# A change to a kernel

A Trainium2 kernel in raw Bass. Each change is traced through the code before it is run; then its result is given, and at the end why.

## The inputs

From the reference program:

~~~python
kernel_name = 'mk_decoder_postln_d2_seqx_r8_3d9e60'
~~~

The reference program's inputs, by name, type and shape:

~~~text
x: float32 [4, 256, 256]
ctx_2048: float32 [4, 256, 256]
L0_attn_Wq: float32 [256, 2048]
L0_attn_Wk: float32 [256, 2048]
L0_attn_Wv: float32 [256, 2048]
L0_attn_Wo: float32 [2048, 256]
L0_xattn_decay: float32 [1, 16, 1]
L0_ffn_norm_w: float32 [256]
L0_ffn_gate_w: float32 [32, 256]
L0_ffn_w13: float32 [32, 256, 256]
L0_ffn_w2: float32 [32, 128, 256]
L0_ffn_shared_gate_w: float32 [256, 128]
L0_ffn_shared_up_w: float32 [256, 128]
L0_ffn_shared_down_w: float32 [128, 256]
L1_attn_w_q: float32 [256, 2048]
L1_attn_w_kv: float32 [256, 1024]
L1_attn_w_dense: float32 [2048, 256]
L1_xattn_Wi: float32 [768, 16]
L1_xattn_bi: float32 [16]
L1_xattn_Wf: float32 [768, 16]
L1_xattn_bf: float32 [16]
L1_xattn_ln_scale: float32 [256]
L1_ffn_gate_weight: float32 [64, 256]
L1_ffn_inv_mapping: int32 [8, 8]
L1_ffn_mask_up_W: float32 [8, 256, 8]
L1_ffn_gate_W: float32 [8, 176, 256]
L1_ffn_gate_qa: float32 [8, 8, 8, 256]
L1_ffn_gate_qb: float32 [8, 8, 176, 8]
L1_ffn_gate_scale: float32 [8, 176]
L1_ffn_up_W: float32 [8, 176, 256]
L1_ffn_up_qa: float32 [8, 8, 8, 256]
L1_ffn_up_qb: float32 [8, 8, 176, 8]
L1_ffn_up_scale: float32 [8, 176]
L1_ffn_down_W: float32 [8, 256, 176]
L1_ffn_down_qa: float32 [8, 8, 8, 176]
L1_ffn_down_qb: float32 [8, 8, 256, 8]
L1_ffn_down_scale: float32 [8, 256]
L1_ffn_sh_gate_W: float32 [352, 256]
L1_ffn_sh_up_W: float32 [352, 256]
L1_ffn_sh_down_W: float32 [256, 352]
~~~

## The kernel

This version passes the check below. Parts that the changes do not touch are left out, as marked.

~~~python
from contextlib import ExitStack
import concourse.bass as bass
from concourse import mybir
import numpy as np
P = 128
B, S, D = 4, 256, 256
T = B * S
NT = T // P
DC = D // P
QT = S // P
HALF = T // 2
H, HD = 16, 128
# ... lines 13 to 22 left out
AX = mybir.AxisListType.X
# ... lines 24 to 33 left out
    def sb(self, name, shape, dt=F32):
        return self.stack.enter_context(self.nc.sbuf_tensor(name, shape, dt))
    def at(self, name, shape, address, dt=F32):
        return self.nc.alloc_sbuf_tensor_at(name, shape, dt, offset=address)
    def ps(self, name, shape, dt=F32):
        return self.stack.enter_context(self.nc.psum_tensor(name, shape, dt))
    def sem(self, name):
        if not self.sems:
            self.stack.callback(self.clear)
        self.sems.append(self.nc.alloc_semaphore(name=name))
        return self.sems[-1]
# ... lines 45 to 50 left out
        for sem in self.sems:
# ... lines 52 to 57 left out
    for _ in range(times):
# ... lines 59 to 246 left out
class MaskedAttend(Attend):
# ... lines 248 to 264 left out
    def maxima(self, dve, n, b):
# ... lines 266 to 268 left out
        for i, cells in enumerate((slice(0, P), slice(P, P + S))):
            done = dve.tensor_tensor_reduce(self.probs[:, b, cells], self.score_ps[:, r, cells], self.k.mask_bf[:, cells],
                                            -1.0, 3e38, ALU.add, ALU.min, self.nmax[:, b, i:i + 1])
        done.then_inc(self.maxed, 1)
# ... lines 273 to 278 left out
def layer0_attention(nc, k, I):
    with ExitStack() as stack:
# ... lines 281 to 291 left out
        at = MaskedAttend(m, k, "a0", k.y)
        squared = m.sem("a0_squared")
        x_high, x_low = m.sem("a0_x_high"), m.sem("a0_x_low")
# ... lines 295 to 312 left out
        with nc.Block() as block:
            @block.sync
            def _(sp):
# ... lines 316 to 331 left out
                rows = SLOTS // P // ZERO_DMAS
                for h in range(3, H):
# ... lines 334 to 337 left out
                    if i < ZERO_DMAS:
                        sp.dma_start(k.slots[i * P * rows:(i + 1) * P * rows, :].rearrange("(p r) d -> p (r d)", p=P),
                                     k.zeros[:, None, :].to_broadcast([P, rows * D // k.zeros.shape[1],
                                                                       k.zeros.shape[1]])).then_inc(k.zeroed, 16)
            @block.tensor
            def _(pe):
                def project(h, pair, par, c):
# ... lines 345 to 352 left out
                    if h == 0:
                        pe.wait_ge(x_low, DC * (half + 1))
# ... lines 355 to 366 left out
                    else:
                        tokens = slice(half * HALF, (half + 1) * HALF)
# ... lines 369 to 403 left out
            def _(dve):
# ... lines 405 to 416 left out
                dve.memset(k.zeros[:, :], 0.0).then_inc(k.zeros_ready, 1)
                dve.memset(k.minus_half[:, :], -0.5)
                for half in range(2):
                    tokens = slice(half * HALF, (half + 1) * HALF)
                    for kc in range(DC):
                        dve.wait_ge(x_high, DC * half + kc + 1)
                        dve.tensor_tensor(x_l[:, kc, tokens], k.xT[:, kc, tokens], x_h[:, kc, tokens], ALU.subtract
                                          ).then_inc(x_low, 1)
# ... lines 425 to 490 left out
            def _(act):
# ... lines 492 to 502 left out
                for half in range(2):
                    tokens = slice(half * HALF, (half + 1) * HALF)
                    act.wait_ge(k.x_in[half], 16 * DC)
                    for kc in range(DC):
                        act.activation(x_h[:, kc, tokens], k.xT[:, kc, tokens], ACT.Copy).then_inc(x_high, 1)
# ... lines 508 to 532 left out
SLOTS = E0 * CAP
ZERO_DMAS = 4
# ... lines 535 to 816 left out
def layer0_experts(nc, k, I):
    RING = 4
    with ExitStack() as stack:
        m = Memory(nc, stack)
        rows = m.sb("e_rows", [P, RING, 2, D])
# ... lines 822 to 884 left out
            def _(pool):
                def cut_low(e, r):
                    pool.wait_ge(w_high, e + 1)
                    pool.tensor_tensor(w13_p.l[:, r], w13[:, r], w13_p.h[:, r], ALU.subtract).then_inc(w_low, 1)
                with pool.Fori(0, E0 // RING) as rnd:
                    for r in range(RING):
                        cut_low(RING * rnd + r, r)
# ... lines 892 to 939 left out
            def _(act):
                def keep_rows(e, r):
                    act.wait_ge(turned, e + 1)
                    at_least(act, up_done, e - 1)
                    act.activation(rowsT.h[:, r % 2, :], turn_ps[:, r % 2, :], ACT.Copy).then_inc(rowsT_high, 1)
                def cut_high(e, r, rnd):
                    act.wait_ge(w_in[r], 16 * (rnd + 1))
                    at_least(act, up_done, e - RING + 1)
                    act.activation(w13_p.h[:, r], w13[:, r], ACT.Copy).then_inc(w_high, 1)
                cut_high(0, 0, 0)
                keep_rows(0, 0)
                cut_high(1, 1, 0)
                def emit(rnd, first, last):
                    for r in range(RING):
                        e = RING * rnd + r
                        if not (last and r == RING - 1):
                            keep_rows(e + 1, (r + 1) % RING)
                        if not (last and r >= RING - 2):
                            cut_high(e + 2, (r + 2) % RING, rnd + (r >= RING - 2))
                        act.wait_ge(up_done, e + 1)
                        at_least(act, act_done, e - 1)
                        act.activation(silu[:, r % 2, :], up_ps[:, r % 2, 0:CAP], ACT.Silu).then_inc(silu_done, 1)
                rounds(act, emit, beside=layer1_prefetch)
            @block.vector
            def _(dve):
                def keep_out(e, r, rnd):
                    dve.wait_ge(down_done, e + 1)
                    at_least(dve, stored[r], 16 * rnd)
                    dve.tensor_copy(out[:, r, :, :].rearrange("p s d -> p (s d)"), down_ps[:, r % 2, :]
                                    ).then_inc(out_kept, 1)
                def rows_low(e, r):
                    dve.wait_ge(rowsT_high, e + 1)
                    dve.tensor_tensor(rowsT.l[:, r % 2, :], turn_ps[:, r % 2, :], rowsT.h[:, r % 2, :], ALU.subtract
                                      ).then_inc(rowsT_low, 1)
                rows_low(0, 0)
                def emit(rnd, first, last):
                    for r in range(RING):
                        e = RING * rnd + r
                        if not (last and r == RING - 1):
                            rows_low(e + 1, (r + 1) % RING)
                        dve.wait_ge(silu_done, e + 1)
                        at_least(dve, down_done, e - 1)
                        dve.tensor_tensor(actT[:, r % 2, :], silu[:, r % 2, :], up_ps[:, r % 2, CAP:2 * CAP], ALU.mult
                                          ).then_inc(act_done, 1)
                        if not (first and r == 0):
                            keep_out(e - 1, (r - 1) % RING, rnd - (r == 0))
                rounds(dve, emit, peeled=2)
                keep_out(E0 - 1, RING - 1, E0 // RING - 1)
def norm_tail(block, k, ln, turn_ps, turned, extra_pe=None, pe_after=None, act_after=None, act_first=None):
# ... lines 989 to 991 left out
    def _(act):
        if act_first:
            act_first(act)
        for t in range(NT + LAG + 1):
            if t < NT:
                ln.squares(act, t)
            u = t - LAG - 1
            if u >= 0:
                act.wait_ge(turned, u + 1)
                act.activation(k.xT[:, :, u * P:(u + 1) * P],
                               turn_ps[:, u % 2, 0:D].rearrange("p (c s) -> p c s", c=DC), ACT.Copy
                               ).then_inc(k.xT_ready, 1)
                if act_after and u:
                    act_after(act, u - 1)
        if act_after:
            act_after(act, NT - 1)
    @block.tensor
    def _(pe):
        if extra_pe:
            extra_pe(pe)
        for t in range(NT):
            pe.wait_ge(ln.normed, t + 1)
            if t >= 2:
                pe.wait_ge(k.xT_ready, base + t - 1)
            for c in range(DC):
                last = pe.transpose(turn_ps[:, t % 2, c * P:(c + 1) * P], k.x[:, t, c * P:(c + 1) * P], k.ident[:, :])
            last.then_inc(turned, 1)
            if pe_after and t:
                pe.wait_ge(k.xT_ready, base + t)
                pe_after(pe, t - 1)
        if pe_after:
            pe.wait_ge(k.xT_ready, base + NT)
            pe_after(pe, NT - 1)
# ... lines 1025 to 1035 left out
def layer1_attention(nc, k, I):
    UNITS = B * H
    STEPS = 2 * H
    with ExitStack() as stack:
# ... lines 1040 to 1042 left out
        w_p, x_p = Parts(m, "a1_w", [P, 2, DC, HD]), k.c_p
# ... lines 1044 to 1046 left out
        at = MaskedAttend(m, k, "a1", k.h)
        fetched = k.fetched
        part = m.sem("a1_part")
        w_in = [m.sem("a1_w_in0"), m.sem("a1_w_in1")]
        w_high, w_low = m.sem("a1_w_high"), m.sem("a1_w_low")
        x_low = m.sem("a1_x_low")
# ... lines 1053 to 1055 left out
        EARLY = 4
        first = [("x", 0), ("v", 0), ("x", 1), ("v", 1), ("kb", (0, 0)), ("qb", (0, 0)), ("qb", (1, 0)),
# ... lines 1058 to 1072 left out
        def got(t, j):
            row = TOP0 * t + j
# ... lines 1075 to 1082 left out
        with nc.Block() as block:
            @block.sync
            def _(sp):
                for step in range(STEPS):
                    at_least(sp, w_low, step - 1)
                    head = step % H
                    sp.dma_start(w[:, step % 2], I["L1_attn_w_q"][:, head * HD:(head + 1) * HD
                                                                  ].rearrange("(c p) d -> p c d", p=P)
                                 ).then_inc(w_in[step % 2], 16)
                    if step == 6:
                        layer1_loads(sp, k, I)
                    if step == 20:
                        sp.wait_ge(job_kept, number["k", 7] + 1)
                        sp.dma_start(k.spread_w, I["spread"]).then_inc(k.spread_in, 16)
                sp.wait_ge(at.turned, UNITS)
                sp.dma_start(k.c_tok[:, :, :], I["ctx_2048"].rearrange("b (t p) d -> p (b t) d", p=P)
                             ).then_inc(k.ctx1_in, 16)
# ... lines 1100 to 1137 left out
            def _(pe):
                def job(kind, which):
# ... lines 1140 to 1160 left out
                    elif kind == "qb":
                        step, b = which
                        pe.wait_ge(w_low, step + 1)
                        pe.wait_ge(x_low, 2 * b + 2)
# ... lines 1165 to 1173 left out
                    else:
                        half = which // H
                        pe.wait_ge(w_low, which + 1)
                        pe.wait_ge(x_low, 4 * half + 4)
# ... lines 1178 to 1205 left out
            def _(dve):
                parts = [0]
                def add(t):
                    dve.wait_ge(fetched[t], TOP0 * 16)
                    for j in range(TOP0 - 1):
                        dve.scalar_tensor_tensor(k.y[:, t, :], got(t, j), k.weight[:, t, j:j + 1], k.y[:, t, :],
                                                 ALU.mult, ALU.add).then_inc(part, 1)
                        parts[0] += 1
                        dve.wait_ge(part, parts[0])
# ... lines 1215 to 1221 left out
                def low(t):
                    cells = slice(t * P, (t + 1) * P)
                    dve.wait_ge(job_kept, number["x", t] + 1)
                    dve.tensor_tensor(x_p.l[:, :, cells], k.xT[:, :, cells], x_p.h[:, :, cells], ALU.subtract
                                      ).then_inc(x_low, 1)
# ... lines 1227 to 1260 left out
            def _(act):
                def keep(kind, which):
# ... lines 1263 to 1265 left out
                    if kind == "x":
# ... lines 1267 to 1269 left out
                        done = act.activation(x_p.h[:, :, cells], both, ACT.Copy)
                    elif kind == "v":
                        done = act.activation(v[:, which, :], from_, ACT.Copy)
                    elif kind == "kb":
                        g, b = which
                        done = act.activation(kT[:, g, b * S:(b + 1) * S], from_[:, 0:S], ACT.Copy)
                    elif kind == "qb":
                        step, b = which
                        done = act.activation(q[:, 2 * b + step, :], from_[:, 0:S], ACT.Copy, scale=HD ** -0.5)
                    elif kind == "k":
                        half, g = divmod(which, GROUPS)
                        done = act.activation(kT[:, g, half * HALF:(half + 1) * HALF], from_, ACT.Copy)
                    else:
                        r = 2 * (which % 2)
                        done = act.activation(q[:, r:r + 2, :].rearrange("p t d -> p (t d)"), from_, ACT.Copy,
                                              scale=HD ** -0.5)
                    done.then_inc(job_kept, 1)
# ... lines 1287 to 1320 left out
def layer1_project(nc, k, I):
# ... lines 1322 to 1324 left out
    with ExitStack() as stack:
# ... lines 1326 to 1332 left out
        rounded = m.at("p1_rounded", [P, H, T], k.ctxT_at, F32R)
        projected = m.sem("p1_projected")
        c_high, c_low = m.sem("p1_c_high"), m.sem("p1_c_low")
# ... lines 1336 to 1340 left out
        def tokens(t):
            return slice(t * P, (t + 1) * P)
        def heads_w(i):
            return slice(i * HEADS_W, (i + 1) * HEADS_W)
        def heads_c(i):
            return slice(i * HEADS_C, (i + 1) * HEADS_C)
        def high_of(t, heads):
            return first_h[:, heads, :] if t == 1 else rounded[:, heads, tokens(t - 2)]
        def low_of(t, heads):
            return rounded[:, heads, tokens(t)]
        with nc.Block() as block:
            @block.tensor
            def _(pe):
                def turn(t):
                    pe.wait_ge(ln.normed, t + 1)
                    if t >= 2:
                        pe.wait_ge(k.xT_ready, base + t - 1)
                    for c in range(DC):
                        last = pe.transpose(turn_ps[:, t % 2, c * P:(c + 1) * P], k.x[:, t, c * P:(c + 1) * P],
                                            k.ident[:, :])
                    last.then_inc(turned, 1)
                pe.wait_ge(k.wo1_in, 16)
                for h in range(H):
                    last = pe.matmul(y_ps[:, 0, 0:D], k.ctxT[:, h, tokens(0)], k.wo[:, h, :], start=h == 0,
                                     stop=h == H - 1)
                last.then_inc(projected, 1)
                for t in range(1, NT):
                    at_least(pe, ln.summed, t - 1)
                    for h in range(H):
                        if h % HEADS_C == 0:
                            pe.wait_ge(low, CUTS * (t - 1) + h // HEADS_C + 1)
                        if t == 1 and h % HEADS_W == 0:
                            pe.wait_ge(wo_low, h // HEADS_W + 1)
                        last = product(pe, y_ps[:, t % 2, 0:D], (high_of(t, h), low_of(t, h)),
                                       (wo_h[:, h, :], wo_l[:, h, :]), h == 0, h == H - 1)
                    last.then_inc(projected, 1)
                    turn(t - 1)
                turn(NT - 1)
            @block.vector
            def _(dve):
                def cut_low(t, i):
                    dve.wait_ge(high, CUTS * (t - 1) + i + 1)
                    dve.tensor_tensor(low_of(t, heads_c(i)), k.ctxT[:, heads_c(i), tokens(t)], high_of(t, heads_c(i)),
                                      ALU.subtract).then_inc(low, 1)
                for what, i in CUT_ORDER:
                    if what == "c":
                        cut_low(1, i)
                        continue
                    dve.wait_ge(wo_high, i + 1)
                    dve.tensor_tensor(wo_l[:, heads_w(i), :], k.wo[:, heads_w(i), :], wo_h[:, heads_w(i), :],
                                      ALU.subtract).then_inc(wo_low, 1)
                for t in range(NT):
                    dve.wait_ge(projected, t + 1)
                    dve.scalar_tensor_tensor(ln.t[:, t, :], y_ps[:, t % 2, 0:D], 1.0, k.x[:, t, :], ALU.mult,
                                             ALU.add, accum_out=ln.sum[:, t:t + 1]).then_inc(ln.summed, 1)
                    ln.mean(dve, t)
                    if t + 2 < NT:
                        cut_low(t + 2, 0)
                    ln.apply(dve, t)
                    if t + 2 < NT:
                        cut_low(t + 2, 1)
                    if t in (2, 4):
# ... lines 1403 to 1408 stand in the diff
                    ln.power(pool, t)
            @block.scalar
            def _(act):
                def cut_high(t, i):
                    if t >= 2:
                        act.wait_ge(projected, t - 1)
                    act.activation(high_of(t, heads_c(i)), k.ctxT[:, heads_c(i), tokens(t)], ACT.Copy).then_inc(high, 1)
                def keep_turned(t):
                    act.wait_ge(turned, t + 1)
                    act.activation(k.xT[:, :, tokens(t)], turn_ps[:, t % 2, 0:D].rearrange("p (c s) -> p c s", c=DC),
                                   ACT.Copy).then_inc(k.xT_ready, 1)
                act.wait_ge(k.wo1_in, 16)
                for what, i in CUT_ORDER:
                    if what == "c":
                        cut_high(1, i)
                    else:
                        act.activation(wo_h[:, heads_w(i), :], k.wo[:, heads_w(i), :], ACT.Copy).then_inc(wo_high, 1)
                for t in range(NT):
                    if t + 2 < NT:
                        cut_high(t + 2, 0)
                    ln.squares(act, t)
                    if t + 2 < NT:
# ... lines 1431 to 1437 stand in the diff
                        act.activation(k.c_p.h[:, t // 2, :], k.cT[:, t // 2, :], ACT.Copy).then_inc(c_high, 1)
                    if t:
# ... lines 1440 to 1445 stand in the diff
ROWS = P // B
GROUP = P // VW
# ... lines 1448 to 1455 stand in the diff
        i_ps, f_ps = m.ps("g_i_ps", [P, 512]), m.ps("g_f_ps", [P, 512])
        turn_ps = m.ps("g_turn_ps", [P, 512])
        f, mag, e, ln1, logf, F, g, M, mm, nm, least = (m.sb(f"g_{n}", [P, S]) for n in
                                                        ("f", "mag", "e", "ln1", "logf", "F", "g", "M", "m", "nm",
                                                         "least"))
        nM, left, left2 = (m.sb(f"g_{n}", [P, CAUSAL]) for n in ("nM", "left", "left2"))
# ... lines 1462 to 1469 stand in the diff
        step = m.sem("g_step")
        f_biased = m.sem("g_f_biased")
        mag_done = m.sem("g_mag_done")
# ... lines 1473 to 1475 left out
        nM_done = m.sem("g_nM_done")
# ... lines 1477 to 1480 left out
        v_zero = m.sem("g_v_zero")
        w_joined = m.sem("g_w_joined")
        with nc.Block() as block:
            @block.tensor
            def _(pe):
                pe.wait_ge(k.ctx1_in, k.ctx1_loads)
                pe.wait_ge(k.xT_ready, k.xT_count)
                for n, (ps, w) in enumerate(((f_ps, k.w_f), (i_ps, k.w_i))):
                    for c in range(2 * DC):
                        if c == DC:
                            pe.wait_ge(w_joined, n + 1)
                        moving = k.xT if c < DC else k.cT
                        for b in range(B):
                            last = pe.matmul(ps[b * ROWS:(b + 1) * ROWS, 0:S], w[:, c, :],
# ... lines 1495 to 1510 stand in the diff
                    pe.wait_ge(done, 1)
                    for s in range(QT):
                        last = pe.transpose(turn_ps[:, n * S + s * P:n * S + (s + 1) * P], rows[:, s * P:(s + 1) * P],
# ... lines 1514 to 1516 left out
            def _(act):
                act.wait_ge(k.spread_in, 16)
                act.wait_ge(k.xT_ready, k.xT_count)
                for c in range(DC):
                    act.activation(x_p.h[:, c, :], k.xT[:, c, :], ACT.Copy).then_inc(x_high, 1)
                act.wait_ge(gates, 1)
                act.activation(f[:, :], f_ps[:, 0:S], ACT.Identity, bias=k.b_f[:, 0:1]).then_inc(f_biased, 1)
                act.activation(mag[:, :], f_ps[:, 0:S], ACT.Abs, bias=k.b_f[:, 0:1]).then_inc(mag_done, 1)
                act.wait_ge(mag_done, 1)
                act.activation(e[:, :], mag[:, :], ACT.Exp, scale=-1.0).then_inc(e_done, 1)
                act.wait_ge(e_done, 1)
                act.activation(ln1[:, :], e[:, :], ACT.Ln, bias=1.0).then_inc(ln_done, 1)
                for n in BY_ACT:
                    act.wait_ge(stacked, n + 1)
                    act.activation(stack_of(k, n), st_ps[:, n % 4, :], ACT.Copy
                                   ).then_inc(kept_a, 1)
                act.wait_ge(nm_done, 1)
                act.activation(least[:, :], nm[:, :], ACT.Exp).then_inc(least_done, 1)
            @block.vector
            def _(dve):
# ... lines 1537 to 1545 left out
                for c in range(DC):
                    dve.wait_ge(x_high, c + 1)
                    dve.tensor_tensor(x_p.l[:, c, :], k.xT[:, c, :], x_p.h[:, c, :], ALU.subtract).then_inc(x_low, 1)
# ... lines 1549 to 1561 left out
                with nc.allow_low_precision("the rest goes to the next part"):
                    chain(dve.tensor_copy(parts[:, 0, :], nM[:, :]))
                    chain(dve.tensor_tensor(left[:, :], nM[:, :], parts[:, 0, :], ALU.subtract))
                    chain(dve.tensor_copy(parts[:, 1, :], left[:, :]))
                    chain(dve.tensor_tensor(left2[:, :], left[:, :], parts[:, 1, :], ALU.subtract))
                    dve.tensor_copy(parts[:, 2, :], left2[:, :]).then_inc(nM_done, 1)
                chain(dve.tensor_tensor(mm[:, :], F[:, :], M[:, :], ALU.add))
                dve.tensor_scalar(nm[:, :], mm[:, :], -1.0, 88.0, ALU.mult, ALU.min).then_inc(nm_done, 1)
                for n in BY_DVE:
                    dve.wait_ge(stacked, n + 1)
                    dve.tensor_copy(stack_of(k, n), st_ps[:, n % 4, :]
                                    ).then_inc(kept_v, 1)
                dve.wait_ge(turned, 2)
# ... lines 1575 to 1595 stand in the diff
        self.k = k
        self.raw = k.cT[:, 0, :].rearrange("p (q h w) -> p q h w", q=QT, h=LH)
        self.hv, hc0, self.sq, self.hs = (k.y[:, 2 * i:2 * i + 2, :].rearrange("p q (h w) -> p q h w", h=LH)
                                          for i in range(4))
        self.hc = [hc0, k.cT[:, 1, 2 * D:4 * D].rearrange("p (q h w) -> p q h w", q=QT, h=LH)]
        self.norm, self.normed, self.rnorm = (m.sb(f"hn_{n}", [P, QT, LH]) for n in ("norm", "normed", "rnorm"))
# ... lines 1602 to 1609 left out
    def wide(self, a):
        return self.by_head(a)[:, :, :, None].to_broadcast([P, QT, LH, LW])
# ... lines 1612 to 1617 left out
    def do(self, dve, b, i):
        k = self.k
        heads = slice(ROWS * b, ROWS * b + LH)
        hc, var, rstd = self.hc[b % 2], self.var[:, b % 2, :], self.rstd[:, b % 2, :]
        at_least(dve, self.step, self.steps)
        if i == 0:
            dve.wait_ge(self.raw_kept, GROUPS_B * (b + 1))
            done = dve.scalar_tensor_tensor(self.rnorm[:, :, :], self.raw[:, :, :, LW], -1.0, self.raw[:, :, :, LW],
                                            ALU.mult, ALU.max)
        elif i == 1:
            done = dve.tensor_tensor(self.norm[:, :, :], self.rnorm[:, :, :], k.least[:, :, heads], ALU.max)
        elif i == 2:
            done = dve.tensor_scalar(self.normed[:, :, :], self.norm[:, :, :], 1e-6, None, ALU.add)
        elif i == 3:
            done = dve.reciprocal(self.rnorm[:, :, :], self.normed[:, :, :])
        elif i == 4:
            dve.tensor_tensor(self.hv, self.raw[:, :, :, 0:LW],
                              self.rnorm[:, :, :, None].to_broadcast([P, QT, LH, LW]), ALU.mult
                              ).then_inc(self.h_read, 1)
            dve.wait_ge(self.h_read, b + 1)
            done = dve.tensor_reduce(self.by_head(self.hsum), self.hv, AX, ALU.add)
        elif i == 5:
            done = dve.tensor_scalar(self.nmu[:, :], self.hsum[:, :], -1.0 / LW, None, ALU.mult)
        elif i == 6:
            done = dve.tensor_tensor(hc, self.hv, self.wide(self.nmu), ALU.add)
        elif i == 7:
            done = dve.tensor_tensor(self.sq, hc, hc, ALU.mult)
        elif i == 8:
            done = dve.tensor_reduce(self.by_head(self.ssq), self.sq, AX, ALU.add)
        elif i == 9:
            dve.tensor_scalar(var, self.ssq[:, :], 1.0 / LW, 1e-6, ALU.mult, ALU.add
                              ).then_inc(self.var_done, 1)
            return
        elif i == 10:
            dve.wait_ge(self.rstd_done, b + 1)
            done = dve.tensor_tensor(self.hs, hc, self.wide(rstd), ALU.mult)
        else:
            done = dve.tensor_tensor(k.h[:, QT * b:QT * (b + 1), :],
# ... lines 1656 to 1658 left out
        done.then_inc(self.step, 1)
# ... lines 1660 to 1665 left out
class TokenTurn:
    def __init__(self, k, m, tag, banks, first):
        self.k, self.banks, self.first = k, banks, first
        self.base = k.xT_count - first
        self.turned = m.sem(f"{tag}_turned")
    def turn(self, pe, t):
        k = self.k
        pe.wait_ge(k.ln_e.normed, t + 1)
        bank = self.banks[(t - self.first) % len(self.banks)]
        if t - self.first >= len(self.banks):
# ... lines 1676 to 1679 left out
    def keep(self, act, t):
        k = self.k
        act.wait_ge(self.turned, t - self.first + 1)
        bank = self.banks[(t - self.first) % len(self.banks)]
        act.activation(k.xT[:, :, t * P:(t + 1) * P], bank[:, 0:D].rearrange("p (c s) -> p c s", c=DC), ACT.Copy
                       ).then_inc(k.xT_ready, 1)
EARLY = NT // 2
def layer1_lstm(nc, k, I):
    Z_RING, QK_RING = 2, 4
    DECS = 6
    STRIP = 4 * LW
    with ExitStack() as stack:
# ... lines 1692 to 1695 left out
        v_b = m.sb("l_v_b", [P, QT, LH, VW])
        hT = m.sb("l_hT", [P, 2, S])
        g_b = m.sb("l_g_b", [P, 2, QT, LH])
# ... lines 1699 to 1702 left out
        tokens = TokenTurn(k, m, "l_x", [z_ps[:, 0, :], z_ps[:, 1, :]], 0)
# ... lines 1704 to 1711 left out
        v_ready = m.sem("l_v_ready")
        mixed = m.sem("l_mixed")
        hT_kept = m.sem("l_hT_kept")
# ... lines 1715 to 1720 stand in the diff
                pool.wait_ge(v_clear, 1)
                pool.memset(v_b[:, :, :, LW:LW + 1], 1.0).then_inc(v_ones, 1)
                hn.power(pool, 0)
                ln.power(pool, 0)
                ln.power(pool, 1)
                hn.power(pool, 1)
                ln.power(pool, 2)
                ln.power(pool, 3)
            @block.tensor
            def _(pe):
                pe.wait_ge(k.sel_in, 16 * 2)
                def exponents(n):
                    if n >= LH * B:
                        return
                    b, h = n // LH, n % LH
                    at_least(pe, exped, n - Z_RING + 1)
                    z = z_ps[:, n % Z_RING, :]
                    pe.matmul(z.rearrange("p (a s) -> p a s", a=2)[:, :, 0:P], k.ident_bf[:, :],
                              k.after_bf[:, :].rearrange("p (a s) -> p a s", a=2), start=True, stop=False,
                              skip_group_check=True)
                    pe.matmul(z[:, 0:CAUSAL], k.sel[:, h, :], k.nM_rows[:, b, :], start=False, stop=True,
                              skip_group_check=True).then_inc(z_done, 1)
                def products(n):
                    if n >= LH * B:
# ... lines 1745 to 1750 stand in the diff
                            rows = slice(i * STRIP, (i + 1) * STRIP)
                            last = pe.matmul(qk_ps[:, (n + i) % QK_RING, to], k.key_stack[rows, c, keys_at:keys_at + P],
                                             k.x_stack[rows, c, x_at], start=True, stop=True,
                                             tile_position=(i * STRIP, 0))
                    last.then_inc(qk_done, 2)
                def mix(G):
                    b, g = divmod(G, GROUPS_B)
# ... lines 1758 to 1768 left out
                def turn(G):
                    pe.wait_ge(hT_kept, G + 1)
                    at_least(pe, hn.raw_kept, G)
                    for q in range(QT):
                        last = pe.transpose(turn_ps[:, q * P:(q + 1) * P], hT[:, G % 2, q * P:(q + 1) * P],
# ... lines 1774 to 1777 left out
                for n in range(LH * B):
# ... lines 1779 to 1789 left out
                pe.wait_ge(exped, LH * B)
                tokens.turn(pe, 0)
                turn(B * GROUPS_B - 1)
                for t in range(1, EARLY):
                    tokens.turn(pe, t)
            @block.scalar
            def _(act):
                def keep_hT(G):
                    act.wait_ge(mixed, G + 1)
                    at_least(act, turned, G - 1)
                    act.activation(hT[:, G % 2, :], hT_ps[:, 0:S], ACT.Copy).then_inc(hT_kept, 1)
                def keep_raw(G):
                    b, g = divmod(G, GROUPS_B)
# ... lines 1803 to 1808 left out
                for n in range(LH * B):
                    b, h = n // LH, n % LH
                    if n % LH == 0:
# ... lines 1812 to 1829 left out
                tokens.keep(act, 0)
                keep_raw(B * GROUPS_B - 1)
                for t in range(1, EARLY):
                    tokens.keep(act, t)
            @block.vector
            def _(dve):
                def fetch(b):
                    at_least(dve, exped, LH * (b - 1))
                    dve.tensor_copy(g_b[:, b % 2], k.g_tok[:, :, ROWS * b:ROWS * b + LH]).then_inc(batch_ready, 1)
                def values(b):
                    dve.tensor_copy(v_b[:, :, :, 0:LW], k.c_tok[:, QT * b:QT * (b + 1), :].rearrange(
                        "p q (h w) -> p q h w", h=LH)).then_inc(v_ready, 1)
# ... lines 1842 to 1871 left out
KR = K1 * R1
# ... lines 1873 to 1877 left out
def layer1_route(nc, k, I):
    with ExitStack() as stack:
# ... lines 1880 to 1905 left out
        tokens = TokenTurn(k, m, "s_x", [x_ps, turn_ps], EARLY)
# ... lines 1907 to 1939 left out
            def _(sp):
                sp.dma_start(inv_i[:, :], I["inv_mapping"].to_broadcast([P, E1])).then_inc(loaded, 16)
                k.ew.load(sp, 0)
                k.ew.load(sp, 1)
# ... lines 1944 to 2229 left out
        self.I = I
# ... lines 2231 to 2254 left out
        r, I, w_in = e % 2, self.I, self.w_in[e % 2]
# ... lines 2256 to 2328 left out
def layer1_experts(nc, k, I, O):
    with ExitStack() as stack:
# ... lines 2331 to 2374 left out
        with nc.Block() as block:
            @block.sync
            def _(sp):
                for e in range(2, F1):
                    ew.load(sp, e)
                for t in range(NT):
                    sp.wait_ge(ln.normed, t + 1)
                    sp.dma_start(y_out[:, t, :], k.x[:, t, :]).then_inc(k.y_stored, 16)
                sp.wait_ge(k.y_stored, 16 * NT)
            @block.gpsimd
            def _(pool):
                pool.memset(act1[:, :], 0.0).then_inc(cleared, 1)
                for e in range(1, F1):
                    ew.scale(pool, e)
                    ew.cut_mu_low(pool, e)
                    ew.cut_up_low(pool, e)
                    ew.cut_lora_low(pool, e)
                    ew.cut_dqa_low(pool, e)
                    ew.cut_down_low(pool, e)
                for t in range(0, NT, 2):
                    power_of_two(pool, t)
            @block.tensor
            def _(pe):
# ... lines 2398 to 2423 left out
                def gate_up_lora(n):
# ... lines 2425 to 2428 left out
                    for left, right in ((lora.h, aw_p.l), (lora.h, aw_p.h), (lora.l, aw_p.h)):
                        for j in range(2):
                            rows = slice(j * KR, (j + 1) * KR)
# ... lines 2432 to 2537 left out
            def _(dve):
                def keep_xe(n):
                    for c in range(DC):
                        dve.wait_ge(xe_proj, DC * n + c + 1)
                        at_least(dve, xe_high, DC * (n - 1) + c + 1)
                        dve.tensor_tensor(xe[:, c, :], xe_ps[:, c, :], k.xT[:, c, n % 2 * HALF:(n % 2 + 1) * HALF],
# ... lines 2544 to 2621 left out
def layer1(nc, k, I, O):
    with ExitStack() as stack:
        k.ctxT_at = -(-nc.sbuf_base // 32) * 32
        k.ctxT = Memory(nc, stack).sb("attnT1", [P, H, T])
# ... lines 2626 to 2628 left out
    k.sh1_up = k.hT[:, :, 0:2 * SH]
    k.sh1_down = k.wo1[:, 12:12 + SH_TILES, :]
    k.gate_w1 = k.wo1[:, 15, 0:DC * E1].rearrange("p (c e) -> p c e", c=DC)
    with ExitStack() as stack:
        m = Memory(nc, stack)
        k.g_tok = m.sb("g_tok", [P, QT, P])
# ... lines 2635 to 2643 stand in the diff
    with ExitStack() as stack:
        m = Memory(nc, stack)
        k.softT = [m.sb(f"softT{i}", [P, T], F32R) for i in range(2)]
        k.scalar = m.sb("scalar", [P, NT, F1])
# ... lines 2648 to 2659 stand in the diff
    k.head_scale = m.sb("head_scale", [P, D])
    k.iota1 = m.sb("iota1", [P, E1])
    k.iota_p = m.sb("iota_p", [P, 1])
# ... lines 2663 to 2666 left out
                (k.iota_p[:, :], "iota_p"), (k.ones[:, :], "ones1")]
    k.ctx1_loads = 16 * (DC + 1 + len(k.loads1))
def constants1():
# ... lines 2670 to 2681 stand in the diff
            for half in range(2):
                for again in range(2):
                    rep[f, again * SIDE + f % 4 * K1 + j, half * KR + j * R1:half * KR + (j + 1) * R1] = 1.0
    after = np.where(np.arange(P)[:, None] > np.arange(P)[None, :], -1e30, 0.0)
    return {"sel": sel, "rep1": rep, "after_bf": np.concatenate([after, after], 1).astype(mybir.dt.np(BF16)),
            "spread": spread.reshape(P, -1), "iota1": np.tile(np.arange(E1, dtype=np.float32), (P, 1)),
            "iota_p": np.arange(P, dtype=np.float32)[:, None], "ones1": np.ones((P, 1), np.float32)}
def layouts1(a):
    c = np.ascontiguousarray
    z = lambda *s: np.zeros(s, np.float32)
    def gate_rows(w):
        w = np.concatenate([w, z(3 * D, ROWS - LH)], 1)
        return c(w.reshape(GATE_K, P, ROWS).transpose(1, 0, 2))
    def gate_bias(v):
        return np.tile(np.concatenate([v, z(ROWS - LH)]), B)[:, None]
# ... lines 2697 to 2700 left out
    def tiles(g, u):
        gap = np.zeros(g.shape[:-1] + (KR - REST,), np.float32)
        return np.concatenate([g[..., :P], u[..., :P], g[..., P:], gap, u[..., P:], gap], -1)
    lora = np.concatenate([tiles(gqb, np.zeros_like(uqb)), tiles(np.zeros_like(gqb), uqb)], 1)
    gap = z(F1, KR - REST, D)
    down = np.concatenate([dW[:, :P], dW[:, P:], gap, dqb], 1)
    dqa2 = np.concatenate([z(F1, P, KR), dqa[:, :P]], 2)
    dqa3 = np.concatenate([np.concatenate([z(F1, REST, KR), dqa[:, P:]], 2), z(F1, P - REST, P)], 1)
    mu = z(F1, P, D)
    for f in range(F1):
        for again in range(3):
            at = again * SIDE + f % 4 * K1
            mu[f, at:at + K1] = a["L1_ffn_mask_up_W"][f].T
    pad = z(D, SH - ISH)
    return {"w_i": gate_rows(a["L1_xattn_Wi"]), "w_f": gate_rows(a["L1_xattn_Wf"]),
            "b_i": gate_bias(a["L1_xattn_bi"]), "b_f": gate_bias(a["L1_xattn_bf"]),
            "head_scale": np.tile(a["L1_xattn_ln_scale"], (P, 1)),
            "inv_mapping": a["L1_ffn_inv_mapping"].reshape(1, E1), "gate1_wT": c(a["L1_ffn_gate_weight"].T),
            "shared1_up": np.concatenate([a["L1_ffn_sh_gate_W"].T, pad, a["L1_ffn_sh_up_W"].T, pad], 1),
            "shared1_down": np.concatenate([a["L1_ffn_sh_down_W"].T, z(SH - ISH, D)], 0),
            "up1": np.concatenate([tiles(gW, uW), gqa, uqa], 2), "lora1": lora,
            "up_scale1": tiles(a["L1_ffn_gate_scale"], a["L1_ffn_up_scale"]), "down1": down,
            "dqa1": np.concatenate([dqa2, dqa3], 1), "mu1": mu}
def load_x(sp, k, I, half):
    tokens = slice(half * HALF, (half + 1) * HALF)
    for c in range(DC):
        sp.dma_start(k.xT[:, c, tokens], I["xT"][c * P:(c + 1) * P, tokens]).then_inc(k.x_in[half], 16)
# ... lines 2728 to 2747 left out
def build(nc, I, O):
    with ExitStack() as stack:
# ... lines 2750 to 2752 left out
        k.xT = m.sb("xT", [P, DC, T])
        k.cT = m.sb("cT", [P, DC, T])
# ... lines 2755 to 2763 left out
        k.sh_up = m.sb("sh_up", [P, DC, 2 * I0])
        k.sh_down = m.sb("sh_down", [P, D])
        k.weight = m.sb("weight", [P, NT, TOP0])
# ... lines 2767 to 2772 stand in the diff
            m.sem(n) for n in ("x_tok_loaded", "ctx_loaded", "consts", "wo0_in"))
        k.x_in = [m.sem("x_in0"), m.sem("x_in1")]
        k.turns_in, k.masks_in = m.sem("turns_in"), m.sem("masks_in")
        k.xT_ready, k.hT_ready = m.sem("xT_ready"), m.sem("hT_ready")
        k.zeros_ready = m.sem("zeros_ready")
        k.zeroed, k.scattered = m.sem("zeroed"), m.sem("scattered")
# ... lines 2779 to 2784 stand in the diff
        layer1_memory(m, k)
        k.h = m.sb("h", [P, NT, D])
        k.hT = m.sb("hT", [P, DC, T])
        k.y_at = -(-nc.sbuf_base // 32) * 32
        k.y = m.sb("y_moe", [P, NT, D])
        with ExitStack() as inner:
            mi = Memory(nc, inner)
            k.ctxT = mi.sb("attnT", [P, H, T])
            k.wo = mi.sb("wo", [P, H, D])
            k.cos_q, k.cos_k, k.sin_q, k.sin_k = (mi.sb(n, [P, S]) for n in ("cos_q", "cos_k", "sin_q", "sin_k"))
            k.zeros = mi.sb("zeros", [P, 1024])
# ... lines 2796 to 2798 left out
        k.w_kv, k.c_tok, k.wo = k.hT, k.h, k.wo1
        layer0_experts(nc, k, I)
        k.least = m.sb("least", [P, QT, P])
        k.hn = HeadNorm(m, k)
        k.ln_e = NormState(m, k, "ln_e", k.h, k.cT[:, 1, 0:2 * D].rearrange("p (a d) -> p a d", a=2))
# ... lines 2804 to 2810 stand in the diff
        k.kT1 = mk.sb("kT1", [P, GROUPS, T])
        k.v1 = mk.sb("v1", [P, NT, KV])
        layer1(nc, k, I, O)
def constants():
    freqs = (1.0 / 10000.0 ** (np.arange(0, HD, 2, dtype=np.float32) / HD)).astype(np.float32)
    ang = np.outer(np.arange(S, dtype=np.float32), freqs)
    cos, sin = (np.repeat(f(ang).astype(np.float32).T, 2, 0) for f in (np.cos, np.sin))
    sin[0::2] *= -1.0
    scale = np.float32(1.0 / np.sqrt(HD))
    late = np.where(np.arange(P)[None, :] > np.arange(P)[:, None], -1e30, 0.0)
    mask = np.concatenate([late, 0 * late, late], 1)
    return {"ident": np.eye(P, dtype=np.float32), "ident_bf": np.eye(P).astype(mybir.dt.np(BF16)),
            "mask_bf": mask.astype(mybir.dt.np(BF16)), "cos_q": cos * scale, "cos_k": cos, "sin_q": sin * scale,
            "sin_k": sin, "before_bf": np.triu(np.ones((P, P)), 1).astype(mybir.dt.np(BF16)),
            "ones_bf": np.ones((P, P), mybir.dt.np(BF16)),
            "iota_e": np.tile(np.arange(E0, dtype=np.float32), (P, 1))}
def layouts(a):
    c = np.ascontiguousarray
    return {"xT": c(a["x"].reshape(T, D).T), "ctxT": c(a["ctx_2048"].reshape(T, D).T),
            "decay": c(np.repeat(a["L0_xattn_decay"].reshape(H), D // H).reshape(DC, P).T),
            "norm_w": np.tile(a["L0_ffn_norm_w"], (P, 1)), "gate_wT": c(a["L0_ffn_gate_w"].T),
            "shared_up": np.concatenate([a["L0_ffn_shared_gate_w"], a["L0_ffn_shared_up_w"]], 1)}
USED = ("L0_attn_Wk", "L0_attn_Wo", "L0_attn_Wq", "L0_attn_Wv", "L0_ffn_shared_down_w", "L0_ffn_w13", "L0_ffn_w2",
        "L1_attn_w_dense", "L1_attn_w_kv", "L1_attn_w_q", "L1_ffn_down_scale", "after_bf", "b_f", "b_i",
        "before_bf", "cos_k", "cos_q", "ctxT", "ctx_2048", "decay", "down1", "dqa1", "gate1_wT", "gate_wT",
        "head_scale", "ident", "ident_bf", "inv_mapping", "iota1", "iota_e", "iota_p", "lora1",
        "mask_bf", "mu1", "norm_w", "ones1", "ones_bf", "rep1", "sel", "shared1_down", "shared1_up",
        "shared_up", "sin_k", "sin_q", "spread", "up1", "up_scale1", "w_f", "w_i", "x", "xT")
def kernel(**inputs):
    import concourse.bacc as bacc
    from concourse.bass_utils import run_bass_kernel_spmd
    a = {name: np.ascontiguousarray(v) for name, v in inputs.items()}
# ... lines 2843 to 2847 left out
    arrays, I = {}, {}
    for name in sorted(USED):
        v = a[name]
        arrays[f"in_{name}_dram"] = np.ascontiguousarray(v)
        I[name] = nc.dram_tensor(f"in_{name}_dram", v.shape, mybir.dt.from_np(v.dtype), kind="ExternalInput").ap()
    O = {"y": nc.dram_tensor("out_0_dram", (B, S, D), F32, kind="ExternalOutput").ap()}
# ... lines 2854 to 2858 left out
~~~

## The check

Each version is built for the chip and then run in the instruction-level simulator with its race detector on. The run must end, and the outputs must be finite and agree with the reference within bounds. A version can fail by a data race, a semaphore race, a deadlock, NaN or inf, wrong values, a read of memory that it has not written, or a refusal by the build. The simulator fills memory that was never written with NaN and refuses most reads of bytes that still belong to an earlier tile.

## Change 1, to the kernel above

~~~diff
--- before.py
+++ after.py
@@ -1403,6 +1403,13 @@
                         dve.wait_ge(c_high, t // 2)
                         dve.tensor_tensor(k.c_p.l[:, t // 2 - 1, :], k.cT[:, t // 2 - 1, :], k.c_p.h[:, t // 2 - 1, :],
                                           ALU.subtract).then_inc(c_low, 1)
+            @block.sync
+            def _(sp):
+                for c in range(DC):
+                    for part, (done, rows) in enumerate(((c_high, k.c_p.h), (c_low, k.c_p.l))):
+                        sp.wait_ge(done, c + 1)
+                        sp.dma_start(k.key_parts[part * D + c * P:part * D + (c + 1) * P, :], rows[:, c, :].bitcast(F32)
+                                     ).then_inc(k.keys_stored, 16)
             @block.gpsimd
             def _(pool):
                 for t in range(NT):
@@ -1431,7 +1438,7 @@
                         cut_high(t + 2, 1)
                     if t == 1:
                         act.wait_ge(k.spread_in, 16)
-                        act.activation(k.spread[:, :, :, :, :].rearrange("p a b c r -> p (a b c r)"), k.spread_w,
+                        act.activation(k.spread[:, :, :, :].rearrange("p b c r -> p (b c r)"), k.spread_w,
                                        ACT.Copy)
                     if t in (0, 2):
                         act.wait_ge(k.ctx1_in, k.ctx1_loads)
@@ -1440,6 +1447,7 @@
                         keep_turned(t - 1)
                 keep_turned(NT - 1)
 LH, LW = 16, 16
+KEY_LOADS = 8
 STACKS = LH // 2
 VW = 32
 GATE_K = 3 * D // P
@@ -1448,8 +1456,16 @@
 GROUPS_B = LH // GROUP
 NQ = QT * LH
 def stack_of(k, n):
-    of_x, c, half = n // (2 * STACKS), n // 2 % STACKS, n % 2
-    return (k.x_stack if of_x else k.key_stack)[:, c, half * HALF:(half + 1) * HALF]
+    c, half = divmod(n, 2)
+    return k.x_stack[:, c, half * HALF:(half + 1) * HALF]
+def load_keys(sp, k, half):
+    tokens = slice(half * HALF, (half + 1) * HALF)
+    for part in range(2):
+        source = k.key_parts[part * D:(part + 1) * D, tokens].rearrange("(c i w) t -> i w c t", i=2, w=LW)
+        for i in range(2):
+            for again in range(2):
+                first = i * 4 * LW + part * 2 * LW + again * LW
+                sp.dma_start(k.key_stack[first:first + LW, :, tokens].bitcast(F32), source[i]).then_inc(k.keys_in[half], 16)
 def layer1_gates(nc, k, I):
     with ExitStack() as stack:
         m = Memory(nc, stack)
@@ -1462,8 +1478,8 @@
         parts = m.sb("g_parts", [P, 3, CAUSAL], BF16)
         x_p = Parts(m, "g_x", [P, DC, T])
         st_ps = m.ps("g_st_ps", [P, 4, 512])
-        BY_DVE = [n for n in range(4 * STACKS) if n >= 12 and n % 2]
-        BY_ACT = [n for n in range(4 * STACKS) if n not in BY_DVE]
+        BY_DVE = [11, 13, 15]
+        BY_ACT = [n for n in range(2 * STACKS) if n not in BY_DVE]
         x_high, x_low = m.sem("g_x_high"), m.sem("g_x_low")
         stacked, kept_a, kept_v = m.sem("g_stacked"), m.sem("g_kept_a"), m.sem("g_kept_v")
         gates = m.sem("g_gates")
@@ -1495,16 +1511,14 @@
                                              moving[:, c % DC, b * S:(b + 1) * S], start=c == 0, stop=c == 2 * DC - 1,
                                              tile_position=(0, b * ROWS))
                     last.then_inc(gates, 1)
-                for n in range(4 * STACKS):
-                    of_x, c, half = n // (2 * STACKS), n // 2 % STACKS, n % 2
+                pe.wait_ge(x_low, DC)
+                for n in range(2 * STACKS):
+                    c, half = divmod(n, 2)
                     at_least(pe, kept_a, sum(before <= n - 4 for before in BY_ACT))
                     at_least(pe, kept_v, sum(before <= n - 4 for before in BY_DVE))
-                    if n == 2 * STACKS:
-                        pe.wait_ge(x_low, DC)
                     tokens = slice(half * HALF, (half + 1) * HALF)
-                    whole = x_p if of_x else k.c_p
-                    for part, x in enumerate((whole.h, whole.l)):
-                        last = pe.matmul(st_ps[:, n % 4, :], k.spread[:, of_x, part, c % 4, :], x[:, c // 4, tokens],
+                    for part, x in enumerate((x_p.h, x_p.l)):
+                        last = pe.matmul(st_ps[:, n % 4, :], k.spread[:, part, c % 4, :], x[:, c // 4, tokens],
                                          start=part == 0, stop=part == 1)
                     last.then_inc(stacked, 1)
                 for n, (rows, done) in enumerate(((g, g_done), (least, least_done))):
@@ -1575,21 +1589,34 @@
                 dve.tensor_copy(k.g_tok[:, :, :].rearrange("p s q -> p (s q)"), turn_ps[:, 0:S])
                 dve.tensor_copy(k.least[:, :, :].rearrange("p s q -> p (s q)"), turn_ps[:, S:2 * S]).then_inc(kept, 1)
                 dve.wait_ge(kept, 1)
+            def spread_rows(queue, b):
+                for i in range(3):
+                    queue.dma_start(k.nM_rows[i * ROWS:i * ROWS + LH, b, :], parts[b * ROWS:b * ROWS + LH, i, :]
+                                    ).then_inc(k.nM_in[b], 16)
             @block.gpsimd
             def _(pool):
                 pool.memset(k.nM_rows[:, :, :], 0.0).then_inc(v_zero, 1)
+                pool.wait_ge(v_zero, 1)
+                pool.wait_ge(nM_done, 1)
+                spread_rows(pool, 2)
+                spread_rows(pool, 3)
+                for b in (2, 3):
+                    pool.wait_ge(k.nM_in[b], 16 * 3)
             @block.sync
             def _(sp):
-                sp.wait_ge(nM_done, 1)
-                sp.wait_ge(v_zero, 1)
-                for b in range(B):
-                    for i in range(3):
-                        sp.dma_start(k.nM_rows[i * ROWS:i * ROWS + LH, b, :], parts[b * ROWS:b * ROWS + LH, i, :]
-                                     ).then_inc(k.nM_in, 16)
+                sp.wait_ge(k.keys_stored, 16 * 2 * DC)
+                load_keys(sp, k, 0)
+                sp.dma_start(k.sel[:, :, :], I["sel"]).then_inc(k.sel_in, 16)
+                sp.dma_start(k.after_bf[:, :], I["after_bf"]).then_inc(k.sel_in, 16)
                 sp.dma_start(k.gate_w1, I["gate1_wT"].rearrange("(c p) e -> p c e", p=P)).then_inc(k.sh1_in, 16)
                 sp.dma_start(k.sh1_up, I["shared1_up"].rearrange("(c p) e -> p c e", p=P)).then_inc(k.sh1_in, 16)
                 sp.dma_start(k.sh1_down, I["shared1_down"].rearrange("(c p) e -> p c e", p=P)).then_inc(k.sh1_in, 16)
-                sp.wait_ge(k.nM_in, 16 * B * 3)
+                sp.wait_ge(v_zero, 1)
+                sp.wait_ge(nM_done, 1)
+                spread_rows(sp, 0)
+                spread_rows(sp, 1)
+                for b in (0, 1):
+                    sp.wait_ge(k.nM_in[b], 16 * 3)
 class HeadNorm:
     STEPS = 12
     def __init__(self, m, k):
@@ -1715,6 +1742,9 @@
         turned = m.sem("l_turned")
         AT_HEAD = {9: (0, 1, 2, 3), 10: (4,), 11: (5, 6), 12: (7,), 13: (8,), 14: (9,)}
         with nc.Block() as block:
+            @block.sync
+            def _(sp):
+                load_keys(sp, k, 1)
             @block.gpsimd
             def _(pool):
                 pool.memset(v_b[:, :, :, :], 0.0).then_inc(v_clear, 1)
@@ -1745,6 +1775,8 @@
                         return
                     at_least(pe, C_done, n + 2 - QK_RING)
                     b, c = n // LH, n % LH // 2
+                    if n % (2 * LH) == 0:
+                        pe.wait_ge(k.keys_in[n // (2 * LH)], 16 * KEY_LOADS)
                     for keys_at, x_at, to in ((b * S, slice(b * S, (b + 1) * S), slice(0, S)),
                                               (b * S + P, slice(b * S + P, (b + 1) * S), slice(S, CAUSAL))):
                         for i in range(2):
@@ -2635,9 +2667,10 @@
         k.nM_rows = m.sb("nM_rows", [P, B, CAUSAL], BF16)
         k.sel = m.sb("sel", [P, LH, P], BF16)
         k.after_bf = m.sb("after_bf", [P, S], BF16)
-        k.x_stack, k.key_stack = (m.sb(n, [P, STACKS, T], F32R) for n in ("x_stack", "key_stack"))
-        k.nM_in, k.sel_in = m.sem("nM_in"), m.sem("sel_in")
-        layer1_lstm_load(nc, k, I)
+        k.x_stack = m.sb("x_stack", [P, STACKS, T], F32R)
+        k.key_stack = m.sb("key_stack", [P, STACKS, T], F32R)
+        k.nM_in, k.sel_in = [m.sem(f"nM_in{b}") for b in range(B)], m.sem("sel_in")
+        k.keys_in = [m.sem("keys_in0"), m.sem("keys_in1")]
         layer1_gates(nc, k, I)
         layer1_lstm(nc, k, I)
     k.c_stack.close()
@@ -2648,12 +2681,6 @@
         k.ew = ExpertWeights(m, k, I)
         layer1_route(nc, k, I)
         layer1_experts(nc, k, I, O)
-def layer1_lstm_load(nc, k, I):
-    with nc.Block() as block:
-        @block.sync
-        def _(sp):
-            sp.dma_start(k.sel[:, :, :], I["sel"]).then_inc(k.sel_in, 16)
-            sp.dma_start(k.after_bf[:, :], I["after_bf"]).then_inc(k.sel_in, 16)
 def layer1_memory(m, k):
     k.w_i, k.w_f = m.sb("w_i", [P, GATE_K, ROWS]), m.sb("w_f", [P, GATE_K, ROWS])
     k.b_i, k.b_f = m.sb("b_i", [P, 1]), m.sb("b_f", [P, 1])
@@ -2670,12 +2697,11 @@
     sel = np.zeros((P, LH, P), mybir.dt.np(BF16))
     for h in range(LH):
         sel[h:3 * ROWS:ROWS, h] = 1.0
-    spread = np.zeros((P, 2, 2, 4, P), np.float32)
+    spread = np.zeros((P, 2, 4, P), np.float32)
     for row in range(P):
         for c in range(4):
             feature = c * 2 * LW + row // (4 * LW) * LW + row % LW
-            spread[feature, 0, row // (2 * LW) % 2, c, row] = 1.0
-            spread[feature, 1, row // LW % 2, c, row] = LW ** -0.5
+            spread[feature, row // LW % 2, c, row] = LW ** -0.5
     rep = np.zeros((F1, P, P), np.float32)
     for f in range(F1):
         for j in range(K1):
@@ -2767,6 +2793,7 @@
         k.to_slot = m.sb("to_slot", [P, NT, TOP0], I32)
         k.from_slot = m.sb("from_slot", [P, NT, TOP0], I32)
         k.slots = nc.dram_tensor("slots", [SLOTS, D], F32, kind="Internal").ap()
+        k.key_parts = nc.dram_tensor("key_parts", [2 * D, T], F32, kind="Internal").ap()
         k.out_slots = nc.dram_tensor("out_slots", [SLOTS, D], F32, kind="Internal").ap()
         k.minus_half = m.sb("minus_half", [P, 1])
         k.x_tok_loaded, k.ctx_loaded, k.consts, k.wo0_in = (
@@ -2779,6 +2806,7 @@
         k.stored = [m.sem(f"e_stored{r}") for r in range(4)]
         k.xT_count = 0
         k.spread_in = m.sem("spread_in")
+        k.keys_stored = m.sem("keys_stored")
         k.y_stored = m.sem("y_stored")
         k.sh1_in = m.sem("sh1_in")
         k.fetched = [m.sem(f"c_fetched{t}") for t in range(NT)]
@@ -2804,7 +2832,7 @@
         k.c_stack = stack.enter_context(ExitStack())
         mc = Memory(nc, k.c_stack)
         k.c_p = Parts(mc, "c_p", [P, DC, T])
-        k.spread_w, k.spread = k.hT[:, :, :].rearrange("p c t -> p (c t)"), mc.sb("spread", [P, 2, 2, 4, P], F32R)
+        k.spread_w, k.spread = k.hT[:, 0, :], mc.sb("spread", [P, 2, 4, P], F32R)
         k.kv_stack = stack.enter_context(ExitStack())
         mk = Memory(nc, k.kv_stack)
         k.kT1_at = -(-nc.sbuf_base // 32) * 32
~~~

### Trace

1. The hunks, in order.
- `layer1_project`: new sync block stores `k.c_p.h` and `k.c_p.l` into DRAM `k.key_parts`; waits `c_high`, `c_low`; increments `k.keys_stored`.
- ACT copy of `k.spread_w` into `k.spread`, now 4-D.
- `KEY_LOADS = 8`.
- `stack_of` serves only `x_stack`; new `load_keys` fills `k.key_stack` from `k.key_parts` and increments `k.keys_in[half]`.
- `BY_DVE = [11, 13, 15]`; `BY_ACT` is the rest of 0..15.
- PE stacking loop runs 16 trips, after `x_low >= DC`.
- `spread_rows` split between pool (b 2, 3) and sp (b 0, 1); `k.nM_in` per batch; sp also takes `load_keys(…, 0)`, `sel`, `after_bf`.
- `layer1_lstm`: sync block with `load_keys(…, 1)`; PE waits on `keys_in`.
- Semaphores `nM_in0..3`, `keys_in0/1`; block `layer1_lstm_load` removed.
- Constant `spread` shrinks to [P, 2, 4, P].
- New `key_parts` [512, 1024] and `keys_stored`; `k.spread_w = k.hT[:, 0, :]`.

2. Stores into `key_parts`. ACT writes `c_p.h[:, 0]` at t = 0 and `c_p.h[:, 1]` at t = 2, so `c_high` goes to 1, 2. DVE writes `c_p.l[:, 0]` at t = 2 and `c_p.l[:, 1]` at t = 4, so `c_low` goes to 1, 2. With c = 0, sp waits `c_high >= 1` and stores rows 0..127, then waits `c_low >= 1` and stores rows 256..383. With c = 1 the waits are for 2 and the rows are 128..255 and 384..511. Does a store read before its writer ends? `sp.wait_ge(done, c + 1)` meets the increment on the writing instruction itself. All 512 rows are written, and `keys_stored` reaches 64.

3. Lifetime and operands of those stores. The block holds no wait on `keys_stored`, so stores can be in flight after it. The source `c_p` belongs to `k.c_stack`, which closes only after `layer1_lstm`, and no printed line writes it again. `keys_stored` is allocated in `build`. Both sides are F32 after `bitcast(F32)`, so the HWDGE queue performs no cast. The body of `Parts` is left out; T four-byte elements per row match the 1024 columns.

4. Loads into `key_stack`. `sp.wait_ge(k.keys_stored, 16 * 2 * DC)` asks for 64, the full count of the four stores, so the DRAM read follows every write. The second call sits later on the same sp queue, behind that same wait. `first` = i·64 + part·32 + again·16 gives 0, 16, …, 112: eight disjoint groups of 16 partitions that cover all 128. Eight DMAs of 16 give 128 = `16 * KEY_LOADS`. The source view `(c i w)` has c = 256/32 = 8 = STACKS, so `source[i]` is [16, 8, 512], the shape of the destination slice. The partition comes from dim 0 only, and the last dim is a 2 KiB run.

5. Are the values those of the removed matmuls? The old table put feature `c*32 + row//64*16 + row%16` (offset by (c//4)·128) into `row`, from part `row // 32 % 2`, with factor 1.0. For stack 5, row 100: 128 + 32 + 16 + 4 = 180, part 1. New: row 100 = 64 + 32 + 0 + 4, so i = 1, part = 1, w = 4, feature 5·32 + 16 + 4 = 180. For stack 0, row 16: old feature 0, part 0; new again = 1, feature 0, part 0. The scale `LW ** -0.5` belonged to the x side and stays there.

6. PE readers of `key_stack`. `products(n)` with n = 0 waits `keys_in[0] >= 128`, which covers b = 0, 1 (tokens 0..511). At n = 32 it waits `keys_in[1] >= 128` for b = 2, 3 (tokens 512..1023). n ≥ 64 returns before the wait, so index 2 is never formed. The pair loop `(n + i)` and `qk_done, 2` show calls at even n, which include 0 and 32. Half-1 loads write columns 512..1023 while PE reads 0..511, which are disjoint bytes. A DMA now fills an F32R matmul operand through an F32 view; the Trainium skill does not say whether the build rejects this, and the bits are copies of parts already rounded by ACT and DVE.

7. Earlier users of the `key_stack` bytes. It is allocated in the same position as before, after `layer1_project` closes its stack. Its first write is now a DMA in the `layer1_gates` block. The removed `layer1_lstm_load` block held no `wait_ge`, so only its block boundary goes with it; the one that ends `layer1_project` stays. `Memory.clear` is left out. `sel` and `after_bf` still give `sel_in` = 32, met by `pe.wait_ge(k.sel_in, 16 * 2)`.

8. The stacking loop. For n = 4, `kept_a >= 1`: bank 0 was read for n = 0. For n = 12, `kept_a >= 9` covers n = 8. For n = 15, `kept_a >= 11` counts 0..10, and `kept_v >= 1` covers n = 11, the last user of bank 3. ACT takes 13 copies and DVE takes 3, each after `stacked >= n + 1`. Neighbouring n use different banks, and the engines that share a bank, four n apart, are ordered by `stacked`, `kept_a` and `kept_v`. Can DVE block PE in a cycle? DVE raises `x_low` before its gate chain, and PE issues the gate matmuls before `pe.wait_ge(x_low, DC)`. ACT issues `ln_done` before its copies and waits on `nm_done` after them, and DVE gives `nm_done` before its own copies. No cycle forms.

9. `spread`. The constant flattens to 2·4·128 = 1024 columns, `k.hT[:, 0, :]` has T = 1024, and the ACT output view is 1024. The index `[:, part, c % 4, :]` matches `spread[feature, row // LW % 2, c, row]`. The copy still follows `act.wait_ge(k.spread_in, 16)`.

10. `nM_rows`. Pool waits on its own memset through `pool.wait_ge(v_zero, 1)`, then `nM_done`; sp waits for both too. Each batch has three DMAs into partitions 0..15, 32..47, 64..79, so `nM_in[b]` reaches 48, and each wait asks for the full 48. `parts` stays live until both queues pass those waits at the end of the block. Both sides are BF16. Do other lines use `k.nM_in` as one semaphore? The diff shows its only printed uses. PE reads `nM_rows` in the next block with no wait of its own; it relied on the issuing engine waiting before the block ends, and `pool.wait_ge(k.nM_in[b], 16 * 3)` supplies that for b = 2, 3.

11. Moved loads `gate_w1`, `sh1_up`, `sh1_down` now issue before `nM_done`. They overwrite `k.hT` and `k.wo1`. In `layer1_project`, ACT reads `spread_w`, and ACT, DVE and PE read `k.wo`; all of that is in the previous block. No printed line of `layer1_gates` reads `hT` or `wo1`. Lines 1537 to 1561 are partly left out. The ordering rests on the block boundary, the same mechanism that step 10 shows for `nM_rows`.

12. Weighing. Counts, shapes and index maps agree, every DMA wait asks for a full count, and no wait cycle appears. SBUF use shrinks by 4 KiB, and six semaphores are added. The riskiest new access is the DRAM round trip into `key_stack`, closed by `sp.wait_ge(k.keys_stored, 16 * 2 * DC)` and `pe.wait_ge(k.keys_in[n // (2 * LH)], 16 * KEY_LOADS)`. Residual risks are a build refusal over the F32R view and the earlier shared-weight loads. The forecast is a pass.

Verdict before the run: it passes the check (chance of passing: 71 in 100).

### Result

The version passed the check. It also gave the right result on a Trainium2 chip.

## Why change 1 passed

A near version read memory that it had not written, or went out of bounds:

~~~text
RuntimeError: Attempt to read data for sbuf tensor c_rows0_5604 (id: 124) accessed memory that's potentially conflicting with
  - c_p_h (line 35, 
~~~

From that version to this one:

~~~diff
--- before.py
+++ after.py
@@ -1407,7 +1407,7 @@
             def _(sp):
                 for c in range(DC):
-                    for part, (done, rows) in enumerate(((c_high, k.c_rows[0]), (c_low, k.c_rows[1]))):
+                    for part, (done, rows) in enumerate(((c_high, k.c_p.h), (c_low, k.c_p.l))):
                         sp.wait_ge(done, c + 1)
-                        sp.dma_start(k.key_parts[part * D + c * P:part * D + (c + 1) * P, :], rows[:, c, :]
+                        sp.dma_start(k.key_parts[part * D + c * P:part * D + (c + 1) * P, :], rows[:, c, :].bitcast(F32)
                                      ).then_inc(k.keys_stored, 16)
             @block.gpsimd
@@ -1466,5 +1466,5 @@
             for again in range(2):
                 first = i * 4 * LW + part * 2 * LW + again * LW
-                sp.dma_start(k.key_rows[first:first + LW, :, tokens], source[i]).then_inc(k.keys_in[half], 16)
+                sp.dma_start(k.key_stack[first:first + LW, :, tokens].bitcast(F32), source[i]).then_inc(k.keys_in[half], 16)
 def layer1_gates(nc, k, I):
     with ExitStack() as stack:
@@ -2669,7 +2669,5 @@
         k.after_bf = m.sb("after_bf", [P, S], BF16)
         k.x_stack = m.sb("x_stack", [P, STACKS, T], F32R)
-        key_at = -(-nc.sbuf_base // 32) * 32
         k.key_stack = m.sb("key_stack", [P, STACKS, T], F32R)
-        k.key_rows = m.at("key_rows", [P, STACKS, T], key_at)
         k.nM_in, k.sel_in = [m.sem(f"nM_in{b}") for b in range(B)], m.sem("sel_in")
         k.keys_in = [m.sem("keys_in0"), m.sem("keys_in1")]
@@ -2834,7 +2832,5 @@
         k.c_stack = stack.enter_context(ExitStack())
         mc = Memory(nc, k.c_stack)
-        c_at = -(-nc.sbuf_base // 32) * 32
         k.c_p = Parts(mc, "c_p", [P, DC, T])
-        k.c_rows = [mc.at(f"c_rows{part}", [P, DC, T], c_at + part * 4 * DC * T) for part in range(2)]
         k.spread_w, k.spread = k.hT[:, 0, :], mc.sb("spread", [P, 2, 4, P], F32R)
         k.kv_stack = stack.enter_context(ExitStack())
~~~

The weakest place was the DRAM round trip of the keys: which tensor name the new DMAs use for bytes that compute engines write and PE reads. The rule comes from the message and the check: the simulator refuses most reads of bytes that were last written under another tensor, this DMA's source read among them.

The near version laid F32 aliases over the same addresses: `k.c_rows` by `mc.at(...)` over `k.c_p`, and `k.key_rows` over `k.key_stack`. ACT writes `k.c_p.h[:, t // 2, :]`, and the first store read those bytes as `k.c_rows[0]`. The message names that pair, `c_rows0_5604` against `c_p_h`. Nothing printed writes under the name `c_rows0`. The `key_rows` alias would likely have failed the same way at the matmul that reads `k.key_stack` (not run).

The passing version keeps the writer's name and changes only the view: `rows[:, c, :].bitcast(F32)` and `k.key_stack[first:first + LW, :, tokens].bitcast(F32)`. Both DMA sides stay F32, which matters because the Trainium skill, "DMA: Bandwidth & Descriptors", says a float32r destination always casts and only the GpSimd queue casts.

Order is held by `sp.wait_ge(done, c + 1)`, by `keys_stored` at 16·2·2 = 64 and by `keys_in` at 8·16 = 128. The near version had the same waits and differs only in the aliases and views, so its refusal is one of naming; whether it would have been right on a chip is not run.

The trace in hindsight. The forecast was right. Steps 2 to 4 carried it: the stores read `c_p.h` and `c_p.l` after ACT and DVE write them, and `keys_stored` = 64 and `keys_in` = 128 are full counts. No step asked under which tensor name the DMAs touch those bytes, which is where the near version failed.

The counts of step 12 stand: dropping the key half of `spread` takes it from 8 KiB to 4 KiB per partition, and the added semaphores are 3 + 2 + 1 = 6.

The run settles step 6's doubt about filling an F32R operand through an F32 view, and step 11's about the earlier shared-weight loads. Steps 3, 7, 10 and 11 rested on left-out lines (`Parts`, `Memory.clear`, block-end ordering).

To carry over. When a change adds a DMA that needs another dtype for SBUF bytes an engine already wrote, check that it reads through the writer's own tensor with a `bitcast` view, not through a second tensor allocated at the same address.
